# A change to a kernel

A Trainium2 kernel in Tile for eight cores. Each change is traced through the code before it is run; then its result is given, and at the end why.

## The inputs

From the reference program:

~~~python
kernel_name = 'mk_conv_preact_d2_conv_nchw384_d61436'
def setup_float32(seed: int = 0):
    np.random.seed(seed)
    _w = jnp.asarray
    def _rec_inputs():
        import jax
        import jax.numpy as jnp
        _gk = jax.random.key(0)
        x = -0.0003483 + 1 * jax.random.normal(jax.random.fold_in(_gk, 1), (1, 384, 192, 192), jnp.float32)
        return x
    x = _rec_inputs()
    def _L0_conv_setup():
        import jax, jax.numpy as jnp
        import numpy as np
        from jax import lax
        DIM = 384
        HEADS = 8
        DS = 2
        def _topk_softmax(attn, kk):
            idx = lax.top_k(attn, kk)[1]
            mask = jax.nn.one_hot(idx, attn.shape[-1], dtype=attn.dtype).sum(-2)
            return jax.nn.softmax(jnp.where(mask > 0, attn, -jnp.inf), axis=-1)
        key = jax.random.key(0)
        ks = jax.random.split(key, 6)
        d = DIM
        x = jax.random.normal(ks[0], (1, d, 192, 192), jnp.float32)
        w_qkv = jax.random.normal(ks[1], (3 * d, d), jnp.float32) * 0.02
        b_qkv = jnp.zeros((3 * d,), jnp.float32)
        w_dw = jax.random.normal(ks[2], (3 * d, 1, 3, 3), jnp.float32) * 0.1
        b_dw = jnp.zeros((3 * d,), jnp.float32)
        w_proj = jax.random.normal(ks[3], (d, d), jnp.float32) * 0.02
        b_proj = jnp.zeros((d,), jnp.float32)
        temperature = jnp.ones((HEADS, 1, 1), jnp.float32)
        a1 = jnp.array([0.2], jnp.float32)
        a2 = jnp.array([0.2], jnp.float32)
        a3 = jnp.array([0.2], jnp.float32)
        a4 = jnp.array([0.2], jnp.float32)
        return {'x': x, 'w_qkv': w_qkv, 'b_qkv': b_qkv, 'w_dw': w_dw, 'b_dw': b_dw, 'w_proj': w_proj, 'b_proj': b_proj, 'temperature': temperature, 'a1': a1, 'a2': a2, 'a3': a3, 'a4': a4}
    _L0_conv_all = _L0_conv_setup()
    _L0_conv_in = {k: v for k, v in _L0_conv_all.items() if k in ('w_qkv', 'b_qkv', 'w_dw', 'b_dw', 'w_proj', 'b_proj', 'temperature', 'a1', 'a2', 'a3', 'a4', )}
    del _L0_conv_all
    def _L1_conv_setup():
        import jax, jax.numpy as jnp
        import numpy as np
        STRIDE = 1
        PAD = 3
        def _dwconv(x, w, stride, pad):
            C = x.shape[1]
            return jax.lax.conv_general_dilated(x, w, window_strides=(stride, stride), padding=[(pad, pad), (pad, pad)], dimension_numbers=('NCHW', 'OIHW', 'NCHW'), feature_group_count=C)
        key = jax.random.key(0)
        k1, k2 = jax.random.split(key)
        x = jax.random.normal(k1, (16, 384, 64, 64), dtype=jnp.float32)
        k_sz = 7
        fan_out = 1 * k_sz * k_sz
        std = np.sqrt(2.0 / fan_out).astype(np.float32)
        weight = jax.random.normal(k2, (384, 1, k_sz, k_sz), dtype=jnp.float32) * std
        return {'x': x, 'weight': weight}
    _L1_conv_all = _L1_conv_setup()
    _L1_conv_in = {k: v for k, v in _L1_conv_all.items() if k in ('weight', )}
    del _L1_conv_all
    return {
        "x": x,
        "L0_conv_w_qkv": _L0_conv_in["w_qkv"],
        "L0_conv_b_qkv": _L0_conv_in["b_qkv"],
        "L0_conv_w_dw": _L0_conv_in["w_dw"],
        "L0_conv_b_dw": _L0_conv_in["b_dw"],
        "L0_conv_w_proj": _L0_conv_in["w_proj"],
        "L0_conv_b_proj": _L0_conv_in["b_proj"],
        "L0_conv_temperature": _L0_conv_in["temperature"],
        "L0_conv_a1": _L0_conv_in["a1"],
        "L0_conv_a2": _L0_conv_in["a2"],
        "L0_conv_a3": _L0_conv_in["a3"],
        "L0_conv_a4": _L0_conv_in["a4"],
        "L1_conv_weight": _L1_conv_in["weight"],
    }
def setup_inputs():
    return {k: jnp.asarray(v).astype(jnp.bfloat16) for k, v in setup_float32(0).items()}
~~~

## The kernel

This version passes the check below. Parts that the changes do not touch are left out, as marked.

~~~python
import numpy as np
import ml_dtypes
import concourse.bass as bass
from concourse import mybir
from concourse.libnrt import ArmIdentity, get_dma_mask_from_physical
from concourse.kernels.custom_comms.mesh import tile_mesh_allgather_device, tile_mesh_alltoall_device
BF = mybir.dt.bfloat16
F32 = mybir.dt.float32
ALU = mybir.AluOpType
ACTF = mybir.ActivationFunctionType
AX = mybir.AxisListType
GROUPS = [list(range(8))]
NPX = 12 * 192 * 192
KS = (24, 32, 36, 38)
SEGS = ((0, 1, 2), (2, 3, 4, 5), (5, 6, 7))
BLKS = ((0, 1, 2), (1, 2, 3, 4), (3, 4, 5))
SOFF = (0, 3, 7)
BOFF = (0, 192, 448)
def input_shard_spec():
    return {"L1_conv_weight": (("core_a", "core_b", "hbm"), None, None, None)}
class Pack:
    def __init__(self):
        self.parts, self.n = {}, 0
    def add(self, name, a):
        a = np.asarray(a, np.float64)
        p, shape = a.shape[0], a.shape[1:]
        w = int(np.prod(shape))
        self.parts[name] = (p, shape, self.n, a.reshape(p, w))
        self.n += w
    def array(self, dt):
        out = np.zeros((128, self.n))
        for p, _, o, a in self.parts.values():
            out[:p, o:o + a.shape[1]] = a
        return np.ascontiguousarray(out).astype(dt)
    def view(self, tile, name):
        p, shape, o, a = self.parts[name]
        v = tile[0:p, o:o + a.shape[1]]
        if len(shape) == 2:
            v = v.rearrange("p (a b) -> p a b", a=shape[0])
        return v
def kernel(tc, ins, outs):
    nc = tc.nc
    pid = nc.partition_id()
    x = ins["x"][:, :, :, :].rearrange("o c h w -> (o c) h w")
    xk = x.rearrange("(k p) h w -> p k h w", p=128)
    ch = np.arange(384)
    ind = np.zeros((128, 3, 32)); indT = np.zeros((32, 3, 128))
    ind[ch % 128, ch // 128, ch // 12] = 1
    indT[ch // 12, ch // 128, ch % 128] = 1
    perm = np.zeros((49, 49))
    idx = np.arange(49).reshape(7, 7)
    for k in range(4):
        for o_, i_ in zip(idx.ravel(), np.rot90(idx, k).ravel()):
            perm[i_, o_] += 0.25
    segm = np.zeros((128, 10)); oh48 = np.zeros((128, 3, 48)); same = np.zeros((128, 7, 128)); hsel = np.zeros((8, 3, 128))
    pairs = [(a, t) for t in range(3) for a in range(3) if set(SEGS[a]) & set(SEGS[t])]
    for t in range(3):
        for p in range(128):
            c = 128 * t + p
            segm[p, SOFF[t] + SEGS[t].index(c // 48)] = 1
            oh48[p, t, c % 48] = 1
            hsel[c // 48, t, p] = 1
    for i, (a, t) in enumerate(pairs):
        same[:, i, :] = ((128 * a + np.arange(128))[:, None] // 48) == ((128 * t + np.arange(128))[None, :] // 48)
    hmask = np.ones((104, 2)); hmask[0:4, 0] = 0; hmask[100:104, 1] = 0
    upw = np.zeros((96, 192)); upw[np.arange(192) // 2, np.arange(192)] = 1
    CB = Pack()
    CB.add("eye", np.eye(128)); CB.add("ind", ind); CB.add("perm", perm); CB.add("upw", upw); CB.add("eye64", np.concatenate([np.eye(64), np.eye(64)]))
    CE = Pack()
# ... lines 70 to 76 stand in the diff
    t_ce = nc.inline_tensor(CE.array(np.float32), name="c_early")
    t_edge = nc.inline_tensor(edge.astype(np.float32), name="c_edge")
    AW = 207 * 7
    Ad = nc.dram_tensor("Ad", [48, AW], BF)
    Td = nc.dram_tensor("Td", [104, 48, 728], BF)
    NCH = 8
    CC = 48 // NCH
    Od = nc.dram_tensor("Od", [48, 192, 192], BF)
    Ld = nc.dram_tensor("Ld", [8, 48, 192 * 192], BF)
    const = tc.sbuf_pool(name="const", bufs=1)
    cp = const.__enter__()
    s1c = tc.sbuf_pool(name="s1", bufs=1)
    s1 = s1c.__enter__()
    ET = mybir.EngineType
    msc = tc.manual_schedule(engines={ET.PE, ET.DVE, ET.Activation, ET.Pool, ET.SP})
    msc.__enter__()
    cb = cp.tile([128, CB.n], BF, name="cb")
    cf = cp.tile([128, CF.n], F32, name="cf")
    ce = s1.tile([128, CE.n], F32, name="ce", tag="pool")
    xs_ = cp.tile([128, 3, 28, 192], BF, name="xs_", tag="xs")
    wqkv_n = s1.tile([128, 9, 384], BF, name="wqkv_n", tag="qT")
    wp_n = s1.tile([128, 3, 384], BF, name="wp_n", tag="gda")
    w7 = cp.tile([48, 49], BF, name="w7")
    edg = cp.tile([128, 2], F32, name="edg")
    b_q = cp.tile([128, 9], BF, name="b_q")
    b_d = cp.tile([128, 18], BF, name="b_d")
    dw = cp.tile([128, 9, 9], BF, name="dw")
    b_pj = cp.tile([1, 384], BF, name="b_pj")
    tmp8 = cp.tile([8, 1], BF, name="tmp8")
    a_b = cp.tile([128, 4], BF, name="a_b")
    wq = ins["L0_conv_w_qkv"][:, :].rearrange("(t p) c -> p t c", p=128)
    with nc.allow_non_contiguous_dma(reason="small"):
        nc.scalar.dma_start(out=cb[:], in_=t_cb[:, :])
# ... lines 110 to 133 stand in the diff
    nc.vector.memset(ones32[:], 1.0)
    nc.vector.memset(onesb[:], 1.0)
    nc.vector.memset(mhalf[:], -0.5)
    psp_c = tc.psum_pool(name="psp", bufs=2)
    psp = psp_c.__enter__()
    def bankA(dt=F32):
        return psp.tile([128, 2, 512] if dt == F32 else [128, 2, 1024], dt, name="pa", tag="pa")
    def bankB(dt=F32):
        return psp.tile([128, 2, 512] if dt == F32 else [128, 2, 1024], dt, name="pb", tag="pb")
    dg = cp.tile([128, 81, 64], BF, name="dg")
    nc.gpsimd.tensor_tensor(out=dg[:], in0=ey64.unsqueeze(1).broadcast_to([128, 81, 64]),
                            in1=dw[:].rearrange("p t f -> p (t f)").unsqueeze(2).broadcast_to([128, 81, 64]), op=ALU.mult)
    pt = bankB(BF)
    nc.tensor.transpose(pt[0:49, 0, 0:48], w7[:], ey[0:48, 0:48])
    w7T = cp.tile([49, 48], BF, name="w7T")
    nc.vector.tensor_copy(out=w7T[:], in_=pt[0:49, 0, 0:48])
    p7 = bankB()
    nc.tensor.matmul(p7[0:48, 0, 0:49], w7T[:], perm_t, start=True, stop=True)
    Asb = s1.tile([48, 207, 7], BF, name="Asb", tag="xsT")
    nc.vector.memset(Asb[:], 0.0)
    for d in range(7):
        nc.vector.tensor_copy(out=Asb[:, 103 + 3 - d, :], in_=p7[0:48, 0, 7 * d:7 * d + 7])
    nc.sync.dma_start(out=Ad[:, :], in_=Asb[:].rearrange("c u d -> c (u d)"))
    Adh = Ad[:, :].tensor
    xc = xs_[:, :, 2:26, :].rearrange("p k h w -> p k (h w)")
    ps1 = bankA()
    n = 0
    for k in range(3):
        for i in range(36):
            nc.tensor.matmul(ps1[:, 0, 0:32], xc[:, k, 128 * i:128 * i + 128], indb[:, k, :], start=(n == 0), stop=(n == 107))
            n += 1
    sq = cp.tile([128, 3, 2], F32, name="sq")
    junk = cp.tile([128, 4608], BF, name="junk", tag="Z")
    for k in range(3):
        nc.scalar.activation(out=junk[:, 0:2688], in_=xc[:, k, 0:2688], func=ACTF.Square, accum_out=sq[:, k, 0:1])
        nc.vector.scalar_tensor_tensor(out=junk[:, 2688:4608], in0=xc[:, k, 2688:4608], scalar=1.0, in1=xc[:, k, 2688:4608],
                                       op0=ALU.mult, op1=ALU.mult, accum_out=sq[:, k, 1:2])
    sm1 = cp.tile([128, 32], F32, name="sm1")
    nc.vector.tensor_copy(out=sm1[:], in_=ps1[:, 0, 0:32])
    pst = bankB()
    nc.tensor.matmul(pst[0:32, 0, 0:1], sm1[:], ones32[:], start=True, stop=True)
    for k in range(3):
        nc.tensor.matmul(pst[0:32, 0, 2:4], ind32[:, k, :], sq[:, k, :], start=(k == 0), stop=(k == 2))
    st1 = cp.tile([32, 2], F32, name="st1")
    nc.vector.tensor_copy(out=st1[:, 0:1], in_=pst[0:32, 0, 0:1])
    nc.vector.tensor_reduce(out=st1[:, 1:2], in_=pst[0:32, 0, 2:4], axis=AX.X, op=ALU.add)
    st1g = cp.tile([32, 8, 2], F32, name="st1g")
    tile_mesh_allgather_device(tc, st1g[:], st1[:], "R p f -> S p R f", replica_groups=GROUPS)
    wT = cp.tile([128, 3, 1152], BF, name="wT")
    for k in range(3):
        pt = bankB(BF)
        for t in range(9):
            nc.tensor.transpose(pt[:, t // 8, 128 * (t % 8):128 * (t % 8) + 128], wqkv_n[:, t, 128 * k:128 * k + 128], ey)
        nc.scalar.copy(out=wT[:, k, 0:1024], in_=pt[:, 0, :])
        nc.scalar.copy(out=wT[:, k, 1024:1152], in_=pt[:, 1, 0:128])
    xs2v = s1.tile([128, 3, 12, 192], BF, name="xs2v", tag="qT")
    xs2 = cp.tile([128, 3, 12, 96], BF, name="xs2", tag="Z")
    nc.vector.tensor_tensor(out=xs2v[:], in0=xs_[:, :, 2:26:2, :], in1=xs_[:, :, 3:26:2, :], op=ALU.add)
    def mean_rstd(sums, npart, ng, name):
        mr = cp.tile([npart, 2, ng], F32, name=name)
        m2 = cp.tile([npart, 2, ng], F32, name=name + "t")
        nc.vector.tensor_scalar(out=m2[:], in0=sums, scalar1=1.0 / NPX, scalar2=None, op0=ALU.mult)
        nc.vector.tensor_copy(out=mr[:, 0], in_=m2[:, 0])
        nc.vector.tensor_tensor(out=m2[:, 0], in0=m2[:, 0], in1=m2[:, 0], op=ALU.mult)
        nc.vector.scalar_tensor_tensor(out=m2[:, 1], in0=m2[:, 1], scalar=1e-5, in1=m2[:, 0], op0=ALU.add, op1=ALU.subtract)
# ... lines 199 to 239 stand in the diff
    nc.gpsimd.memset(xr[0:4, :, 0, 4:196], 0.0)
    nc.gpsimd.memset(xr[96:104, :, 1, 4:196], 0.0)
# ... lines 242 to 249 stand in the diff
    for q in range(8):
        cs = slice(6 * q, 6 * q + 6)
        nc.sync.dma_start(out=xr[4:104, cs, 0, 4:196], in_=xh[0:100, bass.ds(pid * 48 + 6 * q, 6), :])
        nc.sync.dma_start(out=xr[0:100, cs, 1, 4:196], in_=xh[92:192, bass.ds(pid * 48 + 6 * q, 6), :])
    load_T(T1, 0)
    qkp = s1.tile([128, 6, 14, 98], BF, name="qkp", tag="pool")
    evc = tc.sbuf_pool(name="ev", bufs=2)
    evp = evc.__enter__()
    def pads(tt):
        nc.vector.memset(tt[:, :, :, 0:1], 0.0)
# ... lines 260 to 266 stand in the diff
                    rr = 4 * u + 2 * i
                    nc.tensor.matmul(pq[:, i, 0:384], wT[:, k, 128 * t:128 * t + 128], xs_[:, k, rr:rr + 2, :].rearrange("p h w -> p (h w)"),
                                     start=(k == 0), stop=(k == 2))
            ev = evp.tile([128, 2, 2, 192], BF, name="ev")
            nc.scalar.activation(out=ev[:].rearrange("p a b w -> p a (b w)"), in_=pq[:, :, 0:384], func=ACTF.Identity, bias=bias[:, t:t + 1])
            vm = evp.tile([128, 2, 192], BF, name="vm")
            nc.vector.tensor_tensor(out=vm[:], in0=ev[:, :, 0, :], in1=ev[:, :, 1, :], op=ALU.max)
            nc.vector.tensor_tensor(out=dst[:, 2 * u:2 * u + 2, 1:97], in0=vm[:, :, 0::2], in1=vm[:, :, 1::2], op=ALU.max)
            if hook:
                hook()
# ... lines 277 to 295 stand in the diff
        for t in range(3):
            c0 = 384 * k + 128 * t
            nc.tensor.transpose(pt[:, c0 // 1024, c0 % 1024:c0 % 1024 + 128], wp_n[:, t, 128 * k:128 * k + 128], ey)
# ... lines 299 to 305 stand in the diff
        for r in range(4):
            for k in range(3):
                c0 = 512 * (r % 2) + 128 * k
# ... lines 309 to 315 stand in the diff
    def flip(t):
        pt = bankA(BF)
        for i in range(2):
            for u in range(6):
                nc.tensor.transpose(pt[0:96, i, 128 * u:128 * u + 128], qk_h[:, 2 * t + i, 96 * u:96 * u + 96], ey)
# ... lines 321 to 353 stand in the diff
    nc.vector.memset(bdA[:], 0.0)
    def softmax():
        def bc(ap, n):
            return ap.unsqueeze(2).broadcast_to([128, 3, n])
        smx = s1.tile([128, 1300], F32, name="smx", tag="qT")
        so_ = [0]
        def small(a, b=None):
            w = a * (b or 1)
            v = smx[:, so_[0]:so_[0] + w]
            so_[0] += w
            return v.rearrange("p (a b) -> p a b", a=a) if b else v
        S = small(150)
        nc.vector.tensor_reduce(out=S[:], in_=payg[:].rearrange("p r f -> p f r"), axis=AX.X, op=ALU.add)
        yield
        nc.vector.tensor_scalar(out=S[:, 144:150], in0=S[:, 144:150], scalar1=1e-24, scalar2=None, op0=ALU.max)
# ... lines 369 to 377 stand in the diff
            pl = [(i, a) for i, (a, tt) in enumerate(pairs) if tt == t]
            for n, (i, a) in enumerate(pl):
                nc.tensor.matmul(prk[:, 0, 48 * t:48 * t + 48], same_t[:, i, :], dk[:, a, :], start=(n == 0), stop=(n == len(pl) - 1))
        nc.vector.tensor_tensor(out=rn[:, 0], in0=rn[:, 0], in1=tmp_c[:], op=ALU.mult)
        yield
        L = small(3, 48)
        nc.vector.tensor_tensor(out=L[:], in0=S[:, 0:144].rearrange("p (j f) -> p j f", j=3), in1=bc(rn[:, 0], 48), op=ALU.mult)
        yield
        nc.vector.tensor_tensor(out=L[:], in0=L[:], in1=prk[:, 0, 0:144].rearrange("p (j f) -> p j f", j=3), op=ALU.mult)
        yield
        srt = small(3, 40)
        wk = small(3, 48)
        for it in range(5):
            for j in range(3):
                src = L[:, j] if it == 0 else wk[:, j]
                nc.vector.max(out=srt[:, j, 8 * it:8 * it + 8], in_=src)
                yield
                if it < 4:
                    nc.vector.match_replace(out=wk[:, j], in_to_replace=srt[:, j, 8 * it:8 * it + 8], in_values=src, imm_value=-1e30)
                    yield
        mx = srt[:, :, 0:1]
        sE = small(3, 38)
        nc.vector.tensor_tensor(out=sE[:], in0=srt[:, :, 0:38], in1=mx.broadcast_to([128, 3, 38]), op=ALU.subtract)
        yield
        nc.scalar.activation(out=sE[:], in_=sE[:], func=ACTF.Exp)
        yield
        E = small(3, 48)
        nc.vector.tensor_tensor(out=E[:], in0=L[:], in1=mx.broadcast_to([128, 3, 48]), op=ALU.subtract)
        yield
        nc.scalar.activation(out=E[:], in_=E[:], func=ACTF.Exp)
        yield
        Z = small(4, 3)
        lo = 0
        for i, kk in enumerate(KS):
            nc.vector.tensor_reduce(out=Z[:, i], in_=sE[:, :, lo:kk], axis=AX.X, op=ALU.add)
            yield
            if i:
                nc.vector.tensor_tensor(out=Z[:, i], in0=Z[:, i], in1=Z[:, i - 1], op=ALU.add)
                yield
            lo = kk
        nc.vector.reciprocal(out=Z[:], in_=Z[:])
        yield
        nc.vector.tensor_tensor(out=Z[:], in0=Z[:], in1=a_b[:].unsqueeze(2).broadcast_to([128, 4, 3]), op=ALU.mult)
        yield
        acc = small(3, 48)
        mk = small(3, 48)
        for i, kk in enumerate(KS):
            d_ = acc if i == 0 else mk
            nc.vector.tensor_tensor(out=d_[:], in0=L[:], in1=srt[:, :, kk - 1:kk].broadcast_to([128, 3, 48]), op=ALU.is_ge)
            yield
            nc.vector.tensor_tensor(out=d_[:], in0=d_[:], in1=bc(Z[:, i], 48), op=ALU.mult)
            yield
            if i:
                nc.vector.tensor_tensor(out=acc[:], in0=acc[:], in1=mk[:], op=ALU.add)
                yield
        nc.vector.tensor_tensor(out=acc[:], in0=acc[:], in1=E[:], op=ALU.mult)
        yield
        for t in range(3):
            ns = len(SEGS[t])
            o0 = BOFF[t] + 48 * SEGS[t][0] - 64 * BLKS[t][0]
            nc.vector.tensor_tensor(out=bdA[:, o0:o0 + 48 * ns].rearrange("p (s d) -> p s d", d=48), in0=acc[:, t].unsqueeze(1).broadcast_to([128, ns, 48]),
                                    in1=segm_t[:, SOFF[t]:SOFF[t] + ns].unsqueeze(2).broadcast_to([128, ns, 48]), op=ALU.mult)
            yield
# ... lines 441 to 451 stand in the diff
    vd = cp.tile([128, 6, 576], BF, name="vd", tag="Z")
    for t in range(3):
        dw_tile(6 + t, vp[:, t], vd, 2 * t)
        hook(8)
    load_T(T2, 1)
    for _ in smg:
        pass
    AT = s1.tile([128, 10, 128], BF, name="AT", tag="gda")
    bdp = s1.tile([128, 10, 2, 64], BF, name="bdp", tag="sgb")
    nc.vector.tensor_copy(out=bdp[:], in_=bdA[:].rearrange("p (b c) -> p b c", c=64).unsqueeze(2).broadcast_to([128, 10, 2, 64]))
    pt = bankB(BF)
    for i in range(10):
        nc.tensor.transpose(pt[:, i // 7, 128 * (i % 7):128 * (i % 7) + 128], bdp[:, i].rearrange("p a c -> p (a c)"), ey)
    nc.vector.tensor_copy(out=AT[:, 0:7].rearrange("p b c -> p (b c)"), in_=pt[:, 0, 0:896])
    nc.scalar.copy(out=AT[:, 7:10].rearrange("p b c -> p (b c)"), in_=pt[:, 1, 0:384])
    g = s1.tile([128, 3, 2, 576], BF, name="g", tag="pool")
    PT = s1.tile([96, 8, 12, 48], BF, name="PT", tag="qT")
    tP = xsT
    psm = psp.tile([128, 2, 512], F32, name="pa", tag="pa")
    for q in range(2):
        for t in range(3):
            ps = bankB()
            nb = len(BLKS[t])
            for bi, B in enumerate(BLKS[t]):
                for j in range(2):
                    nc.tensor.matmul(ps[:, j, 0:288], AT[64 * j:64 * j + 64, BOFF[t] // 64 + bi, :], vd[64 * j:64 * j + 64, B, 288 * q:288 * q + 288],
                                     start=(bi == 0), stop=(bi == nb - 1))
            nc.scalar.activation(out=g[:, t, :, 288 * q:288 * q + 288], in_=ps[:, :, 0:288], func=ACTF.Gelu)
    n = 0
    for q in range(2):
        for j in range(2):
            for i in range(3):
                r = 6 * j + 3 * q + i
                if n % 2 == 0:
                    ps = bankB()
                o_ = ps[0:96, n % 2, 0:384]
                nc.tensor.matmul(o_, onesb[0:1, 0:96], b_pj[:], start=True, stop=False)
                for t in range(3):
                    nc.tensor.matmul(o_, g[:, t, j, 96 * (3 * q + i):96 * (3 * q + i) + 96], wpT[:, t, :], start=False, stop=(t == 2))
                nc.scalar.copy(out=PT[:, :, r, :], in_=o_.rearrange("p (s c) -> p s c", s=8))
                n += 1
            rs = slice(6 * j + 3 * q, 6 * j + 3 * q + 3)
            nc.vector.tensor_tensor(out=tP[:, :, rs], in0=PT[:, :, rs], in1=xsT[:, :, rs], op=ALU.add)
            nc.vector.tensor_tensor(out=tP[:, :, rs], in0=tP[:, :, rs], in1=PT[:, :, rs], op=ALU.mult)
    for r in range(12):
        for f, src in ((0, PT), (1, tP)):
            nc.tensor.matmul(psm[0:104, f, 0:384], onesb[0:96, :], src[:, :, r, :], start=(r == 0), stop=(r == 11))
    p1r = bankB()
    for f in range(2):
        nc.tensor.matmul(p1r[0:104, 0, 32 * f:32 * f + 32], st1[:, f:f + 1].broadcast_to([32, 104]), ey32[0:32, 0:32], start=True, stop=True)
    st1r = cp.tile([104, 2, 32], F32, name="st1r")
    nc.vector.tensor_copy(out=st1r[:].rearrange("p f g -> p (f g)"), in_=p1r[0:104, 0, 0:64])
    st2a = cp.tile([104, 2, 32], F32, name="st2a")
    for f in range(2):
        nc.vector.tensor_reduce(out=st2a[:, f], in_=psm[0:104, f, 0:384].rearrange("p (g c) -> p g c", c=12), axis=AX.X, op=ALU.add)
    st2 = cp.tile([104, 8, 8], F32, name="st2")
    for f in range(2):
        nc.vector.scalar_tensor_tensor(out=st2[:, :, 4 * f:4 * f + 4], in0=st2a[:, f].rearrange("p (s g) -> p s g", g=4), scalar=4.0,
                                       in1=st1r[:, f].rearrange("p (s g) -> p s g", g=4), op0=ALU.mult, op1=ALU.add)
    PTr = cp.tile([96, 100, 48], BF, name="PTr", tag="Z")
    nc.gpsimd.memset(PTr[:, 0:2], 0.0)
    nc.gpsimd.memset(PTr[:, 98:100], 0.0)
    tile_mesh_alltoall_device(tc, PTr[:, 2:98].rearrange("p (r l) c -> p r (l c)", r=8), PT[:].rearrange("p s r c -> p s (r c)"), replica_groups=GROUPS)
    st2g = cp.tile([104, 8, 8], F32, name="st2g")
    tile_mesh_alltoall_device(tc, st2g[:], st2[:], replica_groups=GROUPS)
    s2s = cp.tile([104, 8], F32, name="s2s")
    nc.vector.tensor_reduce(out=s2s[:], in_=st2g[:].rearrange("p r f -> p f r"), axis=AX.X, op=ALU.add)
    mr2 = mean_rstd(s2s[:].rearrange("p (f g) -> p f g", f=2), 104, 4, "mr2")
    nm = cp.tile([104, 2, 4], F32, name="nm")
    for b in range(2):
        nc.vector.tensor_scalar(out=nm[:, b], in0=mr2[:, 0], scalar1=hm[:, b:b + 1], scalar2=None, op0=ALU.mult)
    msc.__exit__(None, None, None)
    psp_c.__exit__(None, None, None)
    evc.__exit__(None, None, None)
    s1c.__exit__(None, None, None)
    psp_c = tc.psum_pool(name="psp2", bufs=2)
    psp = psp_c.__enter__()
    s2c = tc.sbuf_pool(name="s2", bufs=3)
    s2 = s2c.__enter__()
    odv = Od[:, :, :].rearrange("c (b p) w -> b p c w", b=2)
    ov = outs[0][:, :, :, :].rearrange("o c h w -> (o c) (h w)")
    ovr = outs[0][:, :, :, :].rearrange("o c (b p) w -> b p (o c) w", b=2)
    def arms(engine):
        for arm in tc.SwitchCoreId([engine], n=128):
            r = arm.logical % 8
            tgt = next(a for a in (ArmIdentity(k, n=128) for k in range(128)) if a.logical == arm.logical - r)
            yield arm, r, tgt
    with tc.collective(replica_groups=GROUPS, shared_outs=[Ld[:, :, :]], sems=NCH) as cc:
        for q in range(NCH):
            c0 = CC * q
            PD = s2.tile([96, 100, 2, CC], BF, name="PD")
            (nc.vector.tensor_copy if q == 0 else nc.scalar.copy)(out=PD[:], in_=PTr[:, :, c0:c0 + CC].unsqueeze(2).broadcast_to([96, 100, 2, CC]))
            PDf = PD[:].rearrange("p l d c -> p (l d) c")
            for (a, z) in ((c0, c0 + 4), (c0 + 4, c0 + 6)) if (c0 % 12) == 0 else ((c0, c0 + 2), (c0 + 2, c0 + 6)):
                gq = a // 12
                for b in range(2):
                    pu = bankA()
                    for c in range(a, z):
                        lr0 = 48 * b
                        nc.tensor.matmul(pu[0:104, (c - a) // 2, 192 * ((c - a) % 2):192 * ((c - a) % 2) + 192],
                                         PDf[:, 2 * lr0:2 * lr0 + 104, c - c0], upw_t, start=True, stop=True)
                    nb = (z - a) // 2
                    xv = xr[:, a:z, b, 4:196].rearrange("p (n e) w -> p n e w", e=2)
                    nc.vector.scalar_tensor_tensor(out=xv, in0=xv, scalar=nm[:, b, gq:gq + 1], in1=pu[0:104, 0:nb, 0:384].rearrange("p n (e w) -> p n e w", e=2),
                                                   op0=ALU.subtract, op1=ALU.add)
            o = s2.tile([104, CC, 2, 192], BF, name="o")
            for c in range(c0, c0 + CC):
# ... lines 559 to 562 left out
                for dj in range(7):
                    nc.tensor.matmul(pv, T[:, c % 24, :, dj], xr[:, c, :, 1 + dj:193 + dj], start=(dj == 0), stop=(dj == 6))
                tt = s2.tile([104, 2, 192], BF, name="tt")
                nc.scalar.activation(out=tt[:], in_=pv, func=ACTF.Identity, bias=mr2[:, 0, gq:gq + 1], scale=mr2[:, 1, gq:gq + 1])
                nc.vector.tensor_tensor(out=o[:, c - c0], in0=tt[:], in1=xr[:, c, :, 4:196], op=ALU.add)
            for arm, r, tgt in arms(mybir.EngineType.SP):
                for b in range(2):
                    if r:
                        nc.sync.dma_start(out=odv[b][:, c0:c0 + CC, :], in_=o[4:100, :, b, :])
                    else:
                        nc.sync.dma_start(out=ovr[b][:, c0:c0 + CC, :], in_=o[4:100, :, b, :])
            for arm, r, tgt in arms(mybir.EngineType.Pool):
                if r:
                    mask = get_dma_mask_from_physical(int(arm) % 128, int(tgt) % 128)
                    src = Od[c0:c0 + CC, :, :].rearrange("c h w -> c (h w)")
                    cc.remote_dma(Ld[r, c0:c0 + CC, :], src, remote_sem=cc.sems[q], pid=tgt.pa.pnc, routing_id=tgt.pa.rid, dma_engine_mask=mask)
                else:
                    if q == 0:
                        cc.wait_entry_barrier(synchronizes=[Ld[:, :, :]])
                    cc.wait_inc(cc.sems[q], 80, acquire=[Ld[1:8, c0:c0 + CC, :]])
            for arm, r, tgt in arms(mybir.EngineType.SP):
                if r == 0:
                    nc.sync.dma_start(out=ov.rearrange("(r c) f -> r c f", r=8)[1:8, c0:c0 + CC], in_=Ld[1:8, c0:c0 + CC, :])
    for z in (s2c, psp_c, const):
        z.__exit__(None, None, None)
~~~

## The check

Each version is built for the chip and then run in the instruction-level simulator with its race detector on. The run must end, and the outputs must be finite and agree with the reference within bounds. A version can fail by a data race, a semaphore race, a deadlock, NaN or inf, wrong values, a read of memory that it has not written, or a refusal by the build. The simulator fills memory that was never written with NaN and refuses most reads of bytes that still belong to an earlier tile. Tile gives a tile its slot at its first write; tiles of one tag take their slots in the order in which the code first writes them, while other ready work may be reordered; a deadlock over slots is found when the kernel is built.

## Change 1, to the kernel above

~~~diff
--- before.py
+++ after.py
@@ -70,7 +70,10 @@
     CE.add("ind", ind); CE.add("indT", indT); CE.add("hsel", hsel)
     CF = Pack()
     CF.add("segm", segm); CF.add("oh48", oh48)
-    CF.add("hmask", hmask); CF.add("eye", np.eye(128)); CF.add("same", same)
+    fold = np.zeros((128, 2, 128))
+    for i in range(2):
+        fold[np.arange(128), i, 64 * i + np.arange(128) % 64] = 1
+    CF.add("fold", fold); CF.add("hmask", hmask); CF.add("eye", np.eye(128)); CF.add("same", same)
     edge = np.ones((8, 2)); edge[0, 0] = 0; edge[7, 1] = 0
     t_cb = nc.inline_tensor(CB.array(ml_dtypes.bfloat16), name="c_bf")
     t_cf = nc.inline_tensor(CF.array(np.float32), name="c_f32")
@@ -110,24 +113,26 @@
         nc.scalar.dma_start(out=dw[:], in_=ins["L0_conv_w_dw"][:, :, :, :].rearrange("(t p) a i j -> p t (a i j)", p=128))
         for k in range(3):
             nc.sync.dma_start(out=xs_[:, k, 2:26, :], in_=xk[:, k, bass.ds(pid * 24, 24), :])
+        nc.scalar.dma_start(out=ce[:], in_=t_ce[:, :])
         nc.scalar.dma_start(out=w7[:], in_=ins["L1_conv_weight"][:, :, :, :].rearrange("c a i j -> c (a i j)"))
+        nc.scalar.dma_start(out=b_q[:], in_=ins["L0_conv_b_qkv"][:].rearrange("(t p) -> p t", p=128))
         nc.sync.dma_start(out=wqkv_n[:, 0:9], in_=wq[:, :])
-        nc.scalar.dma_start(out=ce[:], in_=t_ce[:, :])
-        nc.sync.dma_start(out=xs_[:, :, 0:2, :], in_=xk[:, :, bass.ds((pid * 24 + 190) % 192, 2), :])
-        nc.sync.dma_start(out=xs_[:, :, 26:28, :], in_=xk[:, :, bass.ds((pid * 24 + 24) % 192, 2), :])
-        nc.sync.dma_start(out=wp_n[:], in_=ins["L0_conv_w_proj"][:, :].rearrange("(t p) c -> p t c", p=128))
-        nc.gpsimd.dma_start(out=b_q[:], in_=ins["L0_conv_b_qkv"][:].rearrange("(t p) -> p t", p=128))
-        for j in range(2):
-            nc.gpsimd.dma_start(out=b_d[64 * j:64 * j + 64], in_=ins["L0_conv_b_dw"][:].rearrange("(t p) -> p t", p=64))
-        nc.gpsimd.dma_start(out=edg[:], in_=t_edge[:, :][bass.ds(pid, 1), :].broadcast_to([128, 2]))
-        nc.sync.dma_start(out=cf[:], in_=t_cf[:, :])
-        nc.sync.dma_start(out=b_pj[:], in_=ins["L0_conv_b_proj"][:].rearrange("(o c) -> o c", o=1))
-        nc.sync.dma_start(out=tmp8[:], in_=ins["L0_conv_temperature"][:, :, :].rearrange("h a b -> h (a b)"))
-        for i in range(4):
-            nc.sync.dma_start(out=a_b[:, i:i + 1], in_=ins[f"L0_conv_a{i+1}"][:].rearrange("(o a) -> o a", o=1).broadcast_to([128, 1]))
+    def late_loads():
+        with nc.allow_non_contiguous_dma(reason="small"):
+            yield nc.sync.dma_start(out=xs_[:, :, 0:2, :], in_=xk[:, :, bass.ds((pid * 24 + 190) % 192, 2), :])
+            yield nc.sync.dma_start(out=xs_[:, :, 26:28, :], in_=xk[:, :, bass.ds((pid * 24 + 24) % 192, 2), :])
+            yield nc.sync.dma_start(out=edg[:], in_=t_edge[:, :][bass.ds(pid, 1), :].broadcast_to([128, 2]))
+            yield nc.sync.dma_start(out=wp_n[:], in_=ins["L0_conv_w_proj"][:, :].rearrange("(t p) c -> p t c", p=128))
+            for j in range(2):
+                yield nc.sync.dma_start(out=b_d[64 * j:64 * j + 64], in_=ins["L0_conv_b_dw"][:].rearrange("(t p) -> p t", p=64))
+            yield nc.sync.dma_start(out=tmp8[:], in_=ins["L0_conv_temperature"][:, :, :].rearrange("h a b -> h (a b)"))
+            yield nc.sync.dma_start(out=cf[:], in_=t_cf[:, :])
+            yield nc.sync.dma_start(out=b_pj[:], in_=ins["L0_conv_b_proj"][:].rearrange("(o c) -> o c", o=1))
+            for i in range(4):
+                yield nc.sync.dma_start(out=a_b[:, i:i + 1], in_=ins[f"L0_conv_a{i+1}"][:].rearrange("(o a) -> o a", o=1).broadcast_to([128, 1]))
     ey, indb, perm_t, upw_t, ey64 = (CB.view(cb, n) for n in ("eye", "ind", "perm", "upw", "eye64"))
     ind32, indTt, hsel_t = (CE.view(ce, n) for n in ("ind", "indT", "hsel"))
-    segm_t, oh_t, hm, ey32, same_t = (CF.view(cf, n) for n in ("segm", "oh48", "hmask", "eye", "same"))
+    segm_t, oh_t, hm, ey32, same_t, fold_t = (CF.view(cf, n) for n in ("segm", "oh48", "hmask", "eye", "same", "fold"))
     ones32 = cp.tile([128, 1], F32, name="ones32")
     onesb = cp.tile([128, 104], BF, name="onesb")
     mhalf = cp.tile([128, 8], F32, name="mhalf")
@@ -199,41 +204,35 @@
         nc.gpsimd.tensor_tensor(out=mr[:, 1], in0=m2[:, 1], in1=mhalf[0:npart, 0:ng], op=ALU.pow)
         return mr
     s1s = cp.tile([32, 2], F32, name="s1s")
-    nc.vector.tensor_reduce(out=s1s[:], in_=st1g[:].rearrange("p r f -> p f r"), axis=AX.X, op=ALU.add)
+    ag1_done = nc.vector.tensor_reduce(out=s1s[:], in_=st1g[:].rearrange("p r f -> p f r"), axis=AX.X, op=ALU.add)
     mr1 = mean_rstd(s1s[:].unsqueeze(2), 32, 1, "mr1")
     pch = bankB()
+    late = late_loads()
+    first_late = next(late)
+    tc.add_manual_dep(first_late.ins, ag1_done.ins.name, mybir.DependencyInfo(mybir.DependencyClass.Sync, mybir.DependencyReason.DATA), reason="later loads behind the first exchange")
+    for _ in late:
+        pass
     for k in range(3):
         nc.tensor.matmul(pch[:, 0, 2 * k:2 * k + 2], indTt[:, k, :], mr1[:].rearrange("p f o -> p (f o)"), start=True, stop=True)
     chn = cp.tile([128, 3, 2], F32, name="chn")
-    ag1_done = nc.vector.tensor_copy(out=chn[:].rearrange("p k f -> p (k f)"), in_=pch[:, 0, 0:6])
-    for (a, z) in ((0, 128), (128, 1152)):
+    nc.vector.tensor_copy(out=chn[:].rearrange("p k f -> p (k f)"), in_=pch[:, 0, 0:6])
+    mhl = cp.tile([128, 3, 2], BF, name="mhl")
+    bias = cp.tile([128, 9], F32, name="bias")
+    def scale_w(a, z):
         for k in range(3):
             nc.vector.tensor_scalar(out=wT[:, k, a:z], in0=wT[:, k, a:z], scalar1=chn[:, k, 1:2], scalar2=None, op0=ALU.mult)
-    mhl = cp.tile([128, 3, 2], BF, name="mhl")
+    def mk_bias(a, z):
+        pbi = bankB()
+        for t in range(a, z):
+            for k in range(3):
+                nc.tensor.matmul(pbi[:, 0, 2 * t:2 * t + 2], wT[:, k, 128 * t:128 * t + 128], mhl[:, k, :], start=(k == 0), stop=(k == 2))
+        nc.vector.tensor_reduce(out=bias[:, a:z], in_=pbi[:, 0, 2 * a:2 * z].rearrange("p (t f) -> p t f", f=2), axis=AX.X, op=ALU.add)
+        nc.vector.tensor_tensor(out=bias[:, a:z], in0=b_q[:, a:z], in1=bias[:, a:z], op=ALU.subtract)
+    scale_w(0, 128)
     nc.vector.tensor_copy(out=mhl[:, :, 0], in_=chn[:, :, 0])
     nc.vector.tensor_tensor(out=mhl[:, :, 1], in0=chn[:, :, 0], in1=mhl[:, :, 0], op=ALU.subtract)
-    pbi = bankB()
-    for t in range(9):
-        for k in range(3):
-            nc.tensor.matmul(pbi[:, 0, 2 * t:2 * t + 2], wT[:, k, 128 * t:128 * t + 128], mhl[:, k, :], start=(k == 0), stop=(k == 2))
-    bias = cp.tile([128, 9], F32, name="bias")
-    nc.vector.tensor_reduce(out=bias[:], in_=pbi[:, 0, 0:18].rearrange("p (t f) -> p t f", f=2), axis=AX.X, op=ALU.add)
-    nc.vector.tensor_tensor(out=bias[:], in0=b_q[:], in1=bias[:], op=ALU.subtract)
-    ptp = bankB()
-    tm8 = cp.tile([8, 1], F32, name="tm8")
-    nc.vector.tensor_copy(out=tm8[:], in_=tmp8[:])
-    for t in range(3):
-        nc.tensor.matmul(ptp[:, 0, t:t + 1], hsel_t[:, t, :], tm8[:], start=True, stop=True)
-    tmp_c = cp.tile([128, 3], F32, name="tmp_c")
-    nc.vector.tensor_copy(out=tmp_c[:], in_=ptp[:, 0, 0:3])
-    bd32 = cp.tile([128, 18], F32, name="bd32")
-    nc.vector.tensor_copy(out=bd32[:], in_=b_d[:])
+    mk_bias(0, 1)
     xh = x.rearrange("c h w -> h c w")
-    first_bg = [True]
-    def gate(d):
-        if first_bg[0]:
-            tc.add_manual_dep(d.ins, ag1_done.ins.name, mybir.DependencyInfo(mybir.DependencyClass.Sync, mybir.DependencyReason.DATA), reason="background loads after the first exchange")
-            first_bg[0] = False
     xr = cp.tile([104, 48, 2, 200], BF, name="xr")
     nc.gpsimd.memset(xr[:, :, :, 0:4], 0.0)
     nc.gpsimd.memset(xr[:, :, :, 196:200], 0.0)
@@ -242,8 +241,7 @@
     T1 = cp.tile([104, 24, 104, 7], BF, name="T1")
     for q in range(16):
         src = bass.AP(Adh, 3 * q * AW + 103 * 7, [[AW, 3], [-7, 104], [1, 728]])
-        d = nc.sync.dma_start(out=Td[:, 3 * q:3 * q + 3, :].rearrange("p c f -> c p f"), in_=src)
-        gate(d)
+        nc.sync.dma_start(out=Td[:, 3 * q:3 * q + 3, :].rearrange("p c f -> c p f"), in_=src)
     def load_T(T, half):
         for q in range(4):
             nc.sync.dma_start(out=T[:, 6 * q:6 * q + 6].rearrange("p c m d -> p c (m d)"), in_=Td[:, 24 * half + 6 * q:24 * half + 6 * q + 6, :])
@@ -260,7 +258,7 @@
         nc.vector.memset(tt[:, :, :, 97:98], 0.0)
     pads(qkp)
     def qkv_tile(t, dst, hook=None):
-        for u in range(7):
+        for u in (1, 2, 3, 4, 5, 0, 6):
             pq = bankA()
             for k in range(3):
                 for i in range(2):
@@ -277,19 +275,38 @@
         nc.vector.tensor_scalar(out=dst[:, 0, 1:97], in0=dst[:, 0, 1:97], scalar1=edg[:, 0:1], scalar2=None, op0=ALU.mult)
         nc.vector.tensor_scalar(out=dst[:, 13, 1:97], in0=dst[:, 13, 1:97], scalar1=edg[:, 1:2], scalar2=None, op0=ALU.mult)
     def dw_tile(t, src, out, o0):
-        ps = [bankB(), bankB()]
-        for tap in range(9):
-            di, dj = tap // 3, tap % 3
-            for q in range(2):
+        for q in range(2):
+            ps = bankB()
+            for tap in range(9):
+                di, dj = tap // 3, tap % 3
                 for i in range(2):
                     for j in range(2):
                         r0 = 6 * j + 3 * q + di
-                        nc.tensor.matmul(ps[i][64 * j:64 * j + 64, q, 0:288], dg[64 * i:64 * i + 64, 9 * t + tap, :],
+                        nc.tensor.matmul(ps[64 * j:64 * j + 64, i, 0:288], dg[64 * i:64 * i + 64, 9 * t + tap, :],
                                          src[64 * i:64 * i + 64, r0:r0 + 3, dj:dj + 96], start=(tap == 0), stop=(tap == 8))
-        for i in range(2):
-            nc.scalar.activation(out=out[:, o0 + i].rearrange("p (q f) -> p q f", q=2), in_=ps[i][:, :, 0:288], func=ACTF.Identity,
-                                 bias=bd32[:, 2 * t + i:2 * t + i + 1])
-    qkv_tile(0, qkp[:, 0])
+            fs = slice(288 * q, 288 * q + 288)
+            nc.scalar.activation(out=out[:, o0, fs], in_=ps[:, 0, 0:288], func=ACTF.Identity, bias=bd32[:, 2 * t:2 * t + 1])
+            nc.vector.tensor_scalar(out=out[:, o0 + 1, fs], in0=ps[:, 1, 0:288], scalar1=bd32[:, 2 * t + 1:2 * t + 2], scalar2=None, op0=ALU.add)
+    n0 = [0]
+    def first_tile():
+        n0[0] += 1
+        if n0[0] == 1:
+            scale_w(128, 1152)
+            mk_bias(1, 9)
+        elif n0[0] >= 5:
+            k = n0[0] - 5
+            nc.vector.tensor_tensor(out=xs2[:, k], in0=xs2v[:, k, :, 0::2], in1=xs2v[:, k, :, 1::2], op=ALU.add)
+    qkv_tile(0, qkp[:, 0], first_tile)
+    qkv_tile(1, qkp[:, 1])
+    ptp = bankB()
+    tm8 = cp.tile([8, 1], F32, name="tm8")
+    nc.vector.tensor_copy(out=tm8[:], in_=tmp8[:])
+    for t in range(3):
+        nc.tensor.matmul(ptp[:, 0, t:t + 1], hsel_t[:, t, :], tm8[:], start=True, stop=True)
+    tmp_c = cp.tile([128, 3], F32, name="tmp_c")
+    nc.vector.tensor_copy(out=tmp_c[:], in_=ptp[:, 0, 0:3])
+    bd32 = cp.tile([128, 18], F32, name="bd32")
+    nc.vector.tensor_copy(out=bd32[:], in_=b_d[:])
     wpT = cp.tile([128, 3, 384], BF, name="wpT")
     pt = bankB(BF)
     for k in range(3):
@@ -299,7 +316,7 @@
     wpf = wpT[:].rearrange("p k o -> p (k o)")
     nc.vector.tensor_copy(out=wpf[:, 0:1024], in_=pt[:, 0, :])
     nc.vector.tensor_copy(out=wpf[:, 1024:1152], in_=pt[:, 1, 0:128])
-    nc.vector.tensor_tensor(out=xs2[:], in0=xs2v[:, :, :, 0::2], in1=xs2v[:, :, :, 1::2], op=ALU.add)
+    qkv_tile(2, qkp[:, 2])
     xsT = s1.tile([96, 8, 12, 48], BF, name="xsT", tag="xsT")
     for r0 in range(0, 12, 4):
         pt = bankA(BF)
@@ -309,7 +326,7 @@
                 nc.tensor.transpose(pt[0:96, r // 2, c0:c0 + 128], xs2[:, k, r0 + r, :], ey)
         for r in range(4):
             nc.scalar.mul(out=xsT[:, :, r0 + r, :], in_=pt[0:96, r // 2, 512 * (r % 2):512 * (r % 2) + 384].rearrange("p (s c) -> p s c", s=8), mul=0.5)
-    for t in range(1, 6):
+    for t in range(3, 6):
         qkv_tile(t, qkp[:, t])
     qk_h = cp.tile([128, 12, 576], BF, name="qk_h", tag="Z")
     qkT = s1.tile([96, 6, 2, 768], BF, name="qkT", tag="qT")
@@ -321,33 +338,35 @@
             o_ = qkT[:, :, :, 128 * t + 64 * i:128 * t + 64 * i + 64]
             i_ = pt[0:96, i, 0:768].rearrange("p (u j c) -> p u j c", j=2, c=64)
             (nc.vector.tensor_copy if i == 0 else nc.scalar.copy)(out=o_, in_=i_)
+    ssq = s1.tile([128, 2, 6], F32, name="ssq")
+    jsq = s1.tile([128, 2, 576], BF, name="jsq", tag="gda")
+    def squares(t):
+        nc.scalar.activation(out=jsq[:, 0], in_=qk_h[:, 2 * t], func=ACTF.Square, accum_out=ssq[:, 0, t:t + 1])
+        nc.vector.scalar_tensor_tensor(out=jsq[:, 1], in0=qk_h[:, 2 * t + 1], scalar=1.0, in1=qk_h[:, 2 * t + 1], op0=ALU.mult, op1=ALU.mult,
+                                       accum_out=ssq[:, 1, t:t + 1])
     for t in range(6):
         dw_tile(t, qkp[:, t], qk_h, 2 * t)
         if t:
             flip(t - 1)
+            squares(t - 1)
     flip(5)
+    squares(5)
     qf = qkT[:].rearrange("p u j c -> p (u j) c")
-    psS, psG = bankB(), bankB()
+    psS, psN = bankB(), bankB()
     so = 0
     for t in range(3):
         k0, kn = 384 + 48 * SEGS[t][0], 48 * len(SEGS[t])
         for n in range(12):
             nc.tensor.matmul(psS[:, 0, so:so + kn], qf[:, n, 128 * t:128 * t + 128], qf[:, n, k0:k0 + kn], start=(n == 0), stop=(n == 11))
         so += kn
-    for a in range(2):
-        for t in range(3):
-            c0 = 384 * a + 128 * t
-            for n in range(12):
-                nc.tensor.matmul(psG[:, a, 128 * t:128 * t + 128], qf[:, n, c0:c0 + 128], qf[:, n, c0:c0 + 128], start=(n == 0), stop=(n == 11))
+    for i in range(2):
+        nc.tensor.matmul(psN[:, 0, 0:6], fold_t[:, i, :], ssq[:, i, :], start=(i == 0), stop=(i == 1))
     pay = s1.tile([128, 150], F32, name="pay")
     sg = s1.tile([128, 10, 48], F32, name="sg", tag="sgb")
     nc.vector.tensor_tensor(out=sg[:], in0=psS[:, 0, 0:480].rearrange("p (s d) -> p s d", d=48), in1=segm_t.unsqueeze(2).broadcast_to([128, 10, 48]), op=ALU.mult)
     for t in range(3):
         nc.vector.tensor_reduce(out=pay[:, 48 * t:48 * t + 48], in_=sg[:, SOFF[t]:SOFF[t] + len(SEGS[t])].rearrange("p s d -> p d s"), axis=AX.X, op=ALU.add)
-    gd = s1.tile([128, 2, 3, 128], F32, name="gd", tag="gda")
-    for a in range(2):
-        nc.vector.tensor_tensor(out=gd[:, a], in0=psG[:, a, 0:384].rearrange("p (t c) -> p t c", t=3), in1=ey32.unsqueeze(1).broadcast_to([128, 3, 128]), op=ALU.mult)
-    nc.vector.tensor_reduce(out=pay[:, 144:150], in_=gd[:].rearrange("p a t c -> p (a t) c"), axis=AX.X, op=ALU.add)
+    nc.vector.tensor_copy(out=pay[:, 144:150], in_=psN[:, 0, 0:6])
     payg = s1.tile([128, 8, 150], F32, name="payg")
     tile_mesh_allgather_device(tc, payg[:], pay[:], "R p f -> S p R f", replica_groups=GROUPS)
     bdA = s1.tile([128, 640], BF, name="bdA")
@@ -369,9 +388,12 @@
         yield
         rn = small(2, 3)
         nc.gpsimd.tensor_tensor(out=rn[:].rearrange("p a j -> p (a j)"), in0=S[:, 144:150], in1=mhalf[:, 0:6], op=ALU.pow)
-        yield
+        for _ in range(6):
+            yield
         dk = small(3, 48)
         nc.vector.tensor_tensor(out=dk[:], in0=oh_t, in1=bc(rn[:, 1], 48), op=ALU.mult)
+        yield
+        yield
         yield
         prk = bankB()
         for t in range(3):
@@ -441,11 +463,13 @@
     vp = s1.tile([128, 3, 14, 98], BF, name="vp", tag="pool")
     pads(vp)
     smg = softmax()
+    nu = [0]
     def hook(n=4):
-        for _ in range(n):
-            next(smg, None)
-    qkv_tile(6, vp[:, 0])
-    hook(7)
+        nu[0] += 1
+        if nu[0] > 3:
+            for _ in range(n):
+                next(smg, None)
+    qkv_tile(6, vp[:, 0], hook)
     for t in (1, 2):
         qkv_tile(6 + t, vp[:, t], hook)
     T2 = cp.tile([104, 24, 104, 7], BF, name="T2", tag="xs")
~~~

### Trace

1. The diff, hunk by hunk.
 - Hunk 1: `fold` [128, 2, 128] joins the `CF` pack, so `cf` gains 256 fp32 columns, 1,024 B per partition. `CE` keeps `ind`, `indT`, `hsel`.
 - Hunk 2: `ce` and `b_q` load on the ACT queue. The halo rows of `xs_`, `edg`, `wp_n`, `b_d`, `tmp8`, `cf`, `b_pj` and `a_b` move into the generator `late_loads`. `fold_t` is a new view of `cf`.
 - Hunk 3: `ag1_done` is now the reduce into `s1s`. The late loads are issued there, the first with a manual dependency. Weight scaling and bias split into `scale_w` and `mk_bias`. The `ptp`, `tm8`, `tmp_c`, `bd32` block leaves this place.
 - Hunk 4: `gate` goes from the `Td` copies.
 - Hunk 5: `qkv_tile` walks `u` as 1..5, 0, 6.
 - Hunk 6: `dw_tile` uses one `pb` tile per `q`. `first_tile` is the hook of tile 0. `qkv_tile(1)` follows, and then the `ptp` block.
 - Hunks 7 and 8: `xs2` add moves into the hook; `qkv_tile(2)` moves before `xsT`.
 - Hunk 9: `ssq`, `jsq` (tag `gda`) and `squares` replace the `psG` Gram diagonal; `psN` is folded by `fold_t`.
 - Hunks 10 and 11: more yields in `softmax`; `hook` skips its first three calls.

2. Late loads. Is each written before its first read?
 - `first_late` waits on `ag1_done`, which stands earlier in the code and reads `st1g`. None of `st1g`'s producers printed here reads a late tile: `ps1` reads `xc`, rows 2 to 25, still loaded early; `pst` uses `ind32`, from `ce`.
 - `b_q` is read in `mk_bias` and is loaded early on ACT. `edg` is read at the end of `qkv_tile`, after the generator has been drained by `for _ in late`. `wp_n`, `b_d`, `tmp8` and `cf` are all written in code order before their readers.
 - The manual dependency points backwards, and nothing printed that `ag1_done` waits for waits in turn for a late load, so it closes no cycle.

3. The split of scaling and bias. `scale_w(0, 128)` writes `wT[:, k, 0:128]`, and `mk_bias(0, 1)` reads exactly those columns and writes `bias[:, 0:1]`. Tile 0 reads the same columns and `bias[:, 0:1]`. On the first hook call `scale_w(128, 1152)` and `mk_bias(1, 9)` finish the other eight tiles before `qkv_tile(1)`. `mhl` is written before the first `mk_bias`. In `pbi`, column pairs 2t are closed groups one after another, so a later start that clears the bank's written-bits breaks no open sum. This is sound.

4. `first_tile` counts. Seven trips give `n0` = 1..7; trips 5, 6, 7 give k = 0, 1, 2, so all three slices of `xs2` are written before `xsT` reads them. `xs2v` holds tag `qT` and its last read is there; `qkT` takes that tag later. This closes.

5. The moved `ptp` block. It reads `hsel_t`, and `ind32, indTt, hsel_t = (CE.view(ce, n) ...)` makes that a view of `ce`. The allocation is unchanged: `ce = s1.tile([128, CE.n], F32, name="ce", tag="pool")`, in a pool opened with `bufs=1`. Who else holds tag `pool`, and when? `qkp = s1.tile([128, 6, 14, 98], BF, name="qkp", tag="pool")`, whose first write is `pads(qkp)`, a DVE memset of column 0. There is one slot for both.
 Before the change, the readers of `ce` (`pst`, `pch`, `ptp`) all stood ahead of `pads(qkp)`. Now the order is: `pch` matmuls, `T1` loads, `pads(qkp)`, `qkv_tile(0)`, `qkv_tile(1)`, then `nc.tensor.matmul(ptp[:, 0, t:t + 1], hsel_t[:, t, :], tm8[:], ...)`.

6. Can the slot pass to `qkp` anyway? A tile's release depends on all its accessors, and the three `ptp` matmuls are accessors of `ce`. So `pads(qkp)` needs those matmuls to have run.
 - The matmuls read `tm8`, written by `nc.vector.tensor_copy(out=tm8[:], in_=tmp8[:])`. That DVE instruction is later in the code than `pads(qkp)`.
 - Order on DVE is fixed: `tc.manual_schedule` names PE, DVE, Activation, Pool and SP, so the copy cannot be lifted ahead of the memset.
 - Cycle: `pads(qkp)` waits for the release of `ce`; the release waits for the `ptp` matmuls; they wait for `tm8`; `tm8` stands behind `pads(qkp)` on DVE.

7. Would freedom of order on DVE break the cycle? If the `tm8` copy ran early, the matmuls would still stand behind `qkv_tile(0)` and `qkv_tile(1)` on PE. Each of these makes seven `pq` tiles from `bankA`, with two slots. The third `pq` needs the first one's ACT evacuation, and `ev` and `vm` have two buffers, freed by DVE maxima. The second maximum writes `dst[:, 2 * u:2 * u + 2, 1:97]`, that is `qkp`, which has no slot. PE stops within `qkv_tile(0)`, before `ptp`. A second, independent path therefore also closes.

8. Could `ce` be dead by another name? `CF` carries `segm`, `oh48`, `fold`, `hmask`, `eye`, `same`; no `hsel`. No hunk gives `ce` another tag or copies `hsel` elsewhere. The read stays on the old tile.

9. Remaining places.
 - Tag `gda`: `wp_n` is last read by the `wpT` transposes, before `squares(0)` first writes `jsq`; `AT` follows. This order holds.
 - `dw_tile`: output partitions 64j, bank i; the `i` groups lie in different banks and the `j` groups in different quadrants, so open sums do not clear one another. ACT reads bank 0 while DVE reads bank 1 of `ps`.
 - `bd32` is written before the first `dw_tile`.
 - `fold_t` maps p to 64i + p % 64: column 64i + c sums rows c and 64 + c of `ssq[:, i, :]`, giving every output partition? For i = 0 the column index is p % 64, so columns 0 to 63 receive the sum; for i = 1, columns 64 to 127. That restores channel 64i + c, agreeing with `flip`'s column 128t + 64i.
 - `hook` in tile 6 skips three of seven calls; the tail loop over `smg` drains the rest.

10. Weighing. Values and the load order hold in the printed lines. The tag `pool` cycle of steps 5 and 6 depends on no timing and is met as soon as slots are allotted, at the build. The simulator's refusal to read an older tile's bytes would need `qkp` to take the slot while a reader of `ce` is outstanding, which the release rule prevents. Forecast: a deadlock over the slot shared by `ce` and `qkp`.

Verdict before the run: it deadlocks (chance of passing: 3 in 100).

### Result

The version deadlocked.

~~~text
concourse.bass_interp.DeadlockException: Deadlock detected!
Tile qkp_417 (needed by I-421, InstMemset from kernel.py::257) is waiting for a slot of tag 'pool' of pool 's1' (bufs=1); all of that tag's slots are held by ce_111.
Tile T2_2009 (needed by I-2245, InstDMACopy from kernel.py::247) is waiting for a slot of tag 'xs' of pool 'const' (bufs=1); all of that tag's slots are held by xs__112.
If the tiles on a line above must be live at the same time, raise bufs= for their tag or give some of them another tag.
Core 0, ins I-422, InstMemset from kernel.py::258 deadlocked waiting for instruction I-421, InstMemset from kernel.py::257 to start in instruction I-422
Core 0, ins I-433, InstTensorTensor from kernel.py::271 deadlocked waiting for instruction I-422, InstMemset from kernel.py::258 to start in instruction I-433
Core 0, ins I-434, InstTensorTensor from kernel.py::272 deadlocked waiting for instruction I-433, InstTensorTensor from kernel.py::271 to complete in instruction I-434
Core 0, ins I-435, InstTensorScalarPtr from kernel.py::223 deadlocked waiting for instruction I-434, InstTensorTensor from kernel.py::272 to start in instruction I-435
Core 0, ins I-436, InstTensorScalarPtr from kernel.py::223 deadlocked waiting for instruction I-435, InstTensorScalarPtr from kernel.py::223 to start in instruction I-436
Core 0, ins I-437, InstTensorScalarPtr from kernel.py::223 deadlocked waiting for instruction I-436, InstTensorScalarPtr from kernel.py::223 to start in instruction I-437
Core 0, ins I-439, InstMatmult from kernel.py::228 deadlocked waiting for instruction I-435, InstTensorScalarPtr from kernel.py::223 to complete in instruction I-439
Core 0, ins I-440, InstMatmult from kernel.py::228 deadlocked waiting for instruction I-436, InstTensorScalarPtr from kernel.py::223 to complete in instruction I-440
Core 0, ins I-440, InstMatmult from kernel.py::228 deadlocked waiting for instruction I-439, InstMatmult from kernel.py::228 to start in instruction I-440
[cut]
~~~

## Trying a fix

Step 5, with the cycle of step 6, found this fault. In the message `qkp_417`, needed by the memset I-421, waits for tag 'pool' held by `ce_111`, whose late reader is the moved `ptp` block through `hsel_t`. The `T2_2009` line is a consequence. A repair must end `ce` at `pch`; `hsel` gets tag `sgb`, idle until `sg`.

~~~diff
--- before.py
+++ after.py
@@ -100,4 +100,5 @@
     wqkv_n = s1.tile([128, 9, 384], BF, name="wqkv_n", tag="qT")
     wp_n = s1.tile([128, 3, 384], BF, name="wp_n", tag="gda")
+    hs = s1.tile([8, 384], F32, name="hs", tag="sgb")
     w7 = cp.tile([48, 49], BF, name="w7")
     edg = cp.tile([128, 2], F32, name="edg")
@@ -126,4 +127,6 @@
             for j in range(2):
                 yield nc.sync.dma_start(out=b_d[64 * j:64 * j + 64], in_=ins["L0_conv_b_dw"][:].rearrange("(t p) -> p t", p=64))
+            h0 = CE.parts["hsel"][2]
+            yield nc.sync.dma_start(out=hs[:], in_=t_ce[0:8, h0:h0 + 384])
             yield nc.sync.dma_start(out=tmp8[:], in_=ins["L0_conv_temperature"][:, :, :].rearrange("h a b -> h (a b)"))
             yield nc.sync.dma_start(out=cf[:], in_=t_cf[:, :])
@@ -132,5 +135,6 @@
                 yield nc.sync.dma_start(out=a_b[:, i:i + 1], in_=ins[f"L0_conv_a{i+1}"][:].rearrange("(o a) -> o a", o=1).broadcast_to([128, 1]))
     ey, indb, perm_t, upw_t, ey64 = (CB.view(cb, n) for n in ("eye", "ind", "perm", "upw", "eye64"))
-    ind32, indTt, hsel_t = (CE.view(ce, n) for n in ("ind", "indT", "hsel"))
+    ind32, indTt = (CE.view(ce, n) for n in ("ind", "indT"))
+    hsel_t = hs[:].rearrange("p (a b) -> p a b", a=3)
     segm_t, oh_t, hm, ey32, same_t, fold_t = (CF.view(cf, n) for n in ("segm", "oh48", "hmask", "eye", "same", "fold"))
     ones32 = cp.tile([128, 1], F32, name="ones32")
~~~

The last reader of `ce` is now `pch`, ahead of `pads(qkp)`. `hs` needs 1,536 B per partition, under the 2,560 B that `bdp` already gives tag `sgb`, so no space is added. Its readers, the `ptp` matmuls, precede the first write of `sg` on every queue. The values are the same fp32 ones. The risk left is a second fault that the deadlock hid, in values or in the reordered softmax steps; the trace found none. Chance of passing: 88 in 100.

The patched version passed the check.

The pass confirms that the deadlock is gone, the `T2_2009` wait with it, and that the values hold in the simulator; the patched version was not run on a chip. The patch cures the fault and gives up no part of the change. It adds one small load, and `ce` still carries an unused `hsel`. "A repair must end `ce` at `pch`" is too strong: moving the `ptp` block back ahead of `pads(qkp)` would also free the slot in time.

## Why change 1 failed

The deciding rule, given by the code and the message, is that tag `pool` of pool `s1` has one slot (`bufs=1`), and a tile keeps it until every reader of that tile is done. The original kernel was protected by code order alone: it ran the `ptp` block, the last reader of `ce`, before `pads(qkp)`.

On a chip. The build stops while the instructions are being ordered, so no program exists and nothing reaches a chip.

The trace in hindsight. Steps 5 and 6 decided it, and they hold. The result settles the questions of steps 6 and 8: the slot does not pass early, and no other name frees `ce`.

Step 7 found a PE stop inside `qkv_tile(0)` through the `bankA` slots. The message shows PE waiting at I-439, the `mk_bias` matmul of the first hook call, so PE stops there after the first `pq`, before the `bankA` slots can matter. Step 7 is right that PE stops within `qkv_tile(0)` and before `ptp`, but it left out the hook's matmuls, and so its mechanism is not the one of this run.

The deadlock left the values of steps 3, 4 and 9 untested. The patched version ran them and passed, so the check found no second fault behind the first.

To carry over. When a block of reads is moved later in a manually scheduled kernel, list the tag of every tile it reads and find the later first write that needs the slot of that tile. Then check that nothing the moved reads wait for, through data, through slots or through the order on their engines, waits in turn for that write. A first write that stands earlier in the code than the moved reads is a warning; it deadlocks only if such a cycle closes.
